# Attention phase of the fused cross-attention and MoE kernel: PSUM banks 6 and 7 reassigned, query buffers split, and per-slot work reordered on TensorE, ScalarE and VectorE

A Trainium2 kernel in raw Bass, reviewed for correctness before it was run.

## The reference

~~~python
import numpy as np
import jax
import jax.numpy as jnp
def _softmax(x, axis=-1):
    return jax.nn.softmax(x, axis=axis)
def _gelu(x):
    return jax.nn.gelu(x, approximate=True)
def _silu(x):
    return jax.nn.silu(x)
def _sigmoid(x):
    return jax.nn.sigmoid(x)
def _layernorm(x, axis=-1, eps=1e-05):
    m = jnp.mean(x, axis=axis, keepdims=True)
    v = jnp.var(x, axis=axis, keepdims=True)
    return (x - m) / jnp.sqrt(v + eps)
def _scatter_add(tgt, idx, src, axis=0):
    return tgt.at[idx].add(src)
def _segment_sum(src, seg, n):
    return jax.ops.segment_sum(src, seg, n)
kernel_name = 'mk_xattn_ffn_d1_seqx_r4_cb5258'
def setup_inputs(seed: int=0):
    np.random.seed(seed)
    _w = jnp.asarray
    def _rec_inputs():
        import jax
        import jax.numpy as jnp
        _rk = jax.random.key(seed)
        x = 7.22e-05 + 1 * jax.random.normal(jax.random.fold_in(_rk, 1), (64, 128, 256), jnp.float32)
        _lenS = 128 - jax.random.randint(jax.random.fold_in(_rk, 7), (64,), 0, max(1, 128 // 4) + 1, jnp.int32)
        _lenS2 = 128 - jax.random.randint(jax.random.fold_in(_rk, 8), (64,), 0, max(1, 128 // 4) + 1, jnp.int32)
        _ctx_1024P = jax.random.normal(jax.random.fold_in(_rk, 11), (64, 16, 256), jnp.float32)
        _ctx_1024c = jax.random.dirichlet(jax.random.fold_in(_rk, 511), 0.3 * jnp.ones((16,), jnp.float32), (64, 128))
        _ctx_1024t = jnp.einsum('bsk,bkd->bsd', _ctx_1024c, _ctx_1024P)
        _ctx_1024t = _ctx_1024t * jax.lax.rsqrt(jnp.mean(jnp.square(_ctx_1024t)) + 1e-12) * 0.953939
        ctx_1024 = 4.13588e-05 + 0.999923 * (_ctx_1024t + 0.3 * jax.random.normal(jax.random.fold_in(_rk, 611), (64, 128, 256), jnp.float32))
        return (x, ctx_1024)
    x, ctx_1024 = _rec_inputs()
    def _L0_xattn_setup():
        import jax, jax.numpy as jnp
        import numpy as np
        import math
        B, S, D, H = (4, 512, 256, 16)
        DH = D // H
        def _split_heads(x):
            b, s, _ = x.shape
            return x.reshape(b, s, H, DH).transpose(0, 2, 1, 3)
        key = jax.random.key(seed)
        ks = jax.random.split(key, 12)
        sc = 1.0 / math.sqrt(D)
        return {'x_q': jax.random.normal(ks[0], (B, S, D), jnp.float32), 'x_kv': jax.random.normal(ks[1], (B, S, D), jnp.float32), 'W_q': jax.random.normal(ks[2], (D, D), jnp.float32) * sc, 'b_q': jnp.zeros((D,), jnp.float32), 'W_k': jax.random.normal(ks[3], (D, D), jnp.float32) * sc, 'b_k': jnp.zeros((D,), jnp.float32), 'W_v': jax.random.normal(ks[4], (D, D), jnp.float32) * sc, 'b_v': jnp.zeros((D,), jnp.float32), 'W_out': jax.random.normal(ks[5], (D, D), jnp.float32) * sc, 'b_out': jnp.zeros((D,), jnp.float32)}
    _L0_xattn_all = _L0_xattn_setup()
    _L0_xattn_in = {k: v for k, v in _L0_xattn_all.items() if k in ('W_q', 'b_q', 'W_k', 'b_k', 'W_v', 'b_v', 'W_out', 'b_out')}
    del _L0_xattn_all
    def _L0_ffn_setup():
        import jax, jax.numpy as jnp
        import numpy as np
        D = 256
        H = 512
        E = 8
        K = 2
        B, T = (4, 512)
        key = jax.random.key(seed)
        ks = jax.random.split(key, 7)
        s = 0.02
        return {'x': jax.random.normal(ks[0], (B, T, D), dtype=jnp.float32), 'W1': jax.random.normal(ks[1], (E, D, 2 * H), dtype=jnp.float32) * s, 'b1': jnp.zeros((E, 2 * H), dtype=jnp.float32), 'W2': jax.random.normal(ks[2], (E, H, D), dtype=jnp.float32) * s, 'b2': jnp.zeros((E, D), dtype=jnp.float32), 'Wr': jax.random.normal(ks[3], (D, E), dtype=jnp.float32) * s, 'br': jnp.zeros((E,), dtype=jnp.float32)}
    _L0_ffn_all = _L0_ffn_setup()
    _L0_ffn_in = {k: v for k, v in _L0_ffn_all.items() if k in ('W1', 'b1', 'W2', 'b2', 'Wr', 'br')}
    del _L0_ffn_all
    return {'x': x, 'ctx_1024': ctx_1024, 'L0_xattn_W_q': _L0_xattn_in['W_q'], 'L0_xattn_b_q': _L0_xattn_in['b_q'], 'L0_xattn_W_k': _L0_xattn_in['W_k'], 'L0_xattn_b_k': _L0_xattn_in['b_k'], 'L0_xattn_W_v': _L0_xattn_in['W_v'], 'L0_xattn_b_v': _L0_xattn_in['b_v'], 'L0_xattn_W_out': _L0_xattn_in['W_out'], 'L0_xattn_b_out': _L0_xattn_in['b_out'], 'L0_ffn_W1': _L0_ffn_in['W1'], 'L0_ffn_b1': _L0_ffn_in['b1'], 'L0_ffn_W2': _L0_ffn_in['W2'], 'L0_ffn_b2': _L0_ffn_in['b2'], 'L0_ffn_Wr': _L0_ffn_in['Wr'], 'L0_ffn_br': _L0_ffn_in['br']}
def reference(x, ctx_1024, L0_xattn_W_q, L0_xattn_b_q, L0_xattn_W_k, L0_xattn_b_k, L0_xattn_W_v, L0_xattn_b_v, L0_xattn_W_out, L0_xattn_b_out, L0_ffn_W1, L0_ffn_b1, L0_ffn_W2, L0_ffn_b2, L0_ffn_Wr, L0_ffn_br):
    import jax
    import jax.numpy as jnp
    def _L0_xattn_ref(x_q, x_kv, W_q, b_q, W_k, b_k, W_v, b_v, W_out, b_out):
        import jax, jax.numpy as jnp
        import numpy as np
        import math
        B, S, D, H = (4, 512, 256, 16)
        DH = D // H
        def _split_heads(x):
            b, s, _ = x.shape
            return x.reshape(b, s, H, DH).transpose(0, 2, 1, 3)
        q = x_q @ W_q.T + b_q
        k = x_kv @ W_k.T + b_k
        v = x_kv @ W_v.T + b_v
        qh, kh, vh = (_split_heads(q), _split_heads(k), _split_heads(v))
        scale = 1.0 / math.sqrt(DH)
        scores = jnp.einsum('bhqd,bhkd->bhqk', qh, kh) * scale
        attn = jax.nn.softmax(scores, axis=-1)
        ctx = jnp.einsum('bhqk,bhkd->bhqd', attn, vh)
        ctx = ctx.transpose(0, 2, 1, 3).reshape(x_q.shape[0], x_q.shape[1], D)
        return ctx @ W_out.T + b_out
    def _L0_ffn_ref(x, W1, b1, W2, b2, Wr, br):
        import jax, jax.numpy as jnp
        import numpy as np
        D = 256
        H = 512
        E = 8
        K = 2
        B, T = (4, 512)
        Bb, Tt, Dd = x.shape
        xf = x.reshape(-1, Dd)
        logits = xf @ Wr + br
        topk_val, topk_idx = jax.lax.top_k(logits, K)
        scores = jax.nn.softmax(topk_val, axis=-1)
        h = jnp.einsum('nd,edh->enh', xf, W1) + b1[:, None, :]
        a, g = jnp.split(h, 2, axis=-1)
        act = jax.nn.silu(a) * g
        out_e = jnp.einsum('enh,ehd->end', act, W2) + b2[:, None, :]
        out_ne = out_e.transpose(1, 0, 2)
        gathered = jnp.take_along_axis(out_ne, topk_idx[:, :, None], axis=1)
        out = jnp.sum(gathered * scores[:, :, None], axis=1)
        return out.reshape(Bb, Tt, Dd)
    x = x + _L0_xattn_ref(_layernorm(x, axis=-1), ctx_1024, L0_xattn_W_q, L0_xattn_b_q, L0_xattn_W_k, L0_xattn_b_k, L0_xattn_W_v, L0_xattn_b_v, L0_xattn_W_out, L0_xattn_b_out)
    x = x + _L0_ffn_ref(_layernorm(x, axis=-1), L0_ffn_W1, L0_ffn_b1, L0_ffn_W2, L0_ffn_b2, L0_ffn_Wr, L0_ffn_br)
    return x
_drawn_inputs = setup_inputs
def setup_inputs(seed=0):
    import zlib
    import numpy as np
    out = dict(_drawn_inputs(seed))
    spreads = {'L0_xattn_b_q': (0.0, 0.385),
     'L0_xattn_b_k': (0.0, 0.8),
     'L0_xattn_b_v': (0.0, 0.1),
     'L0_xattn_b_out': (0.0, 0.1),
     'L0_ffn_b1': (0.0, 0.8),
     'L0_ffn_b2': (0.0, 0.1),
     'L0_ffn_br': (0.0, 0.1)}
    factors = {'L0_ffn_W1': 3.476, 'L0_ffn_W2': 3.451}
    for name, (base, spread) in spreads.items():
        noise = np.random.default_rng([zlib.crc32(name.encode()), seed]).standard_normal(out[name].shape)
        drawn = base * np.exp(spread * noise) if base else spread * noise
        out[name] = jnp.asarray(drawn.astype(out[name].dtype))
    for name, factor in factors.items():
        out[name] = (out[name] * factor).astype(out[name].dtype)
    return out
~~~

## The kernel before

This version passed the check below.

Parts that the change does not touch are left out, as marked.

~~~python
from contextlib import ExitStack
import concourse.bass as bass
from concourse import mybir
F32 = mybir.dt.float32
F32R = mybir.dt.float32r
BF16 = mybir.dt.bfloat16
I32 = mybir.dt.int32
U32 = mybir.dt.uint32
ALU = mybir.AluOpType
ACT = mybir.ActivationFunctionType
AX_X = mybir.AxisListType.X
P = 128
D = 256
KC = D // P
H = 16
DH = D // H
E = 8
TOPK = 2
F = 512
FC = F // P
EPS = 1e-5
SCALE = DH ** -0.5
GB = 4
LB = 8
HC = 4
NCH = H // HC
ROW = 272
TOK, GATE = D, D + 1
EB = 2 * P
ET = EB // P
C_ID, C_TRI, C_ONE, C_I8, C_BASE, C_THR, C_BLK, C_T8, C_P, C_PAR, C_END = 0, 128, 256, 384, 392, 400, 464, 608, 672, 673, 675
C_BQ, C_BK, C_BV, C_WR, C_ALL = 675, 677, 679, 681, 700
DT = 32
def sizes(NB):
    T = NB * P
    REG = T + EB
    NBLK = (T * TOPK + E * (EB - 1)) // EB
    return T, REG, NBLK
def moe_layer(nc, x, ctxT, wqT, wkT, wvT, woT, bo, w1, b1, w2, b2, br, cst, out):
    NB = x.shape[0]
    T, REG, NBLK = sizes(NB)
    NI = NB // LB
    assert NB % LB == 0 and NI >= 3
    xs = nc.dram_tensor("routed_rows", (E * REG + EB, ROW), F32, kind="Internal").ap()
    outer = ExitStack()
    with outer:
        def sem(name):
            return outer.enter_context(nc.semaphore(name))
        bank = [outer.enter_context(nc.psum_tensor(f"bank{i}", [P, 512], F32)) for i in range(8)]
        consts = outer.enter_context(nc.sbuf_tensor("consts", [P, C_ALL], F32))
        cm = outer.enter_context(nc.sbuf_tensor("routed_before", [P, GB + 1, E], BF16))
        ones_bf = outer.enter_context(nc.sbuf_tensor("ones_bf", [P, P], BF16))
# ... lines 53 to 58 left out
def attention(nc, sem, bank, consts, ident, ones_bf, cm, s_const, s_carry, NB, NI, REG, xs,
              x, ctxT, wqT, wkT, wvT, woT, bo, br, cst, out):
    def real(t):
        return 0 <= t < NB
    def count(t, per=1, done=None):
        return t * per + (per if done is None else done)
    def groups(t, per=1):
# ... lines 66 to 68 left out
    with ExitStack() as ctx:
        def sb(name, shape, dt):
            return ctx.enter_context(nc.sbuf_tensor(name, shape, dt))
        w_in = sb("w_in", [P, 4, KC, D], F32)
        w_hi = sb("w_hi", [P, 4, KC, D], F32R)
        w_lo = sb("w_lo", [P, 4, KC, D], F32R)
        bke = sb("bk_by_parity", [P, KC, 2], F32)
        bob = sb("bo_rows", [P, D], F32)
        brb = sb("br_rows", [P, E], F32)
        wrs = consts[:, C_WR:C_WR + KC * E].rearrange("p (c e) -> p c e", c=KC)
        bqc, bkc, bvc = (consts[:, at:at + KC] for at in (C_BQ, C_BK, C_BV))
        tri_bf = sb("tri_bf", [P, P], BF16)
        id_bf = sb("id_bf", [P, P], BF16)
        mhalf = sb("minus_half", [P, 2], F32)
        zero = sb("zero", [P, 2], F32)
        x_in = sb("x_in", [P, LB, D], F32)
        c_in = sb("ctx_T", [P, 2, KC, GB * P], F32)
        xn = sb("xn", [P, LB, D], F32)
        st1 = sb("ln1_stats", [P, 2, 6], F32)
        mv1 = sb("ln1_mean_var", [P, 2, 2], F32)
        ve1 = sb("ln1_var_eps", [P, 2], F32)
        rs1 = sb("ln1_rstd", [P, 2], F32)
        nm1 = sb("ln1_minus_mean", [P, 2], F32)
        nb1 = sb("ln1_shift", [P, 2], F32)
        t_hi = sb("t_hi", [P, 2, 4, GB * P], F32R)
        t_lo = sb("t_lo", [P, 2, 4, GB * P], F32R)
        qT = sb("q_T", [P, 2, KC, GB * P], F32)
        kT = sb("k_T_by_parity", [P, 2, KC, 2, GB * P], F32)
        va = sb("v_ones", [P, LB, H, 32], F32)
        mx = sb("row_max", [P, 2, H], F32)
        nm = sb("minus_max", [P, 2, H], BF16)
        nmT = sb("minus_max_T", [2 * H, 2, P], BF16)
        nmr = sb("minus_max_rows", [P, 2, HC * P], BF16)
        pT = sb("probs_T", [P, NCH, 512], F32)
        ct = sb("ctx_by_token", [P, NCH, P // DT, DT], F32)
        rs = sb("recip_sum", [P, NCH, P // DT], F32)
# ... lines 105 to 164 left out
        def _(sp):
# ... lines 166 to 173 left out
            def before():
# ... lines 175 to 183 left out
                for dst, b in ((bob, bo), (brb, br)):
                    sp.dma_start(dst[:], b.rearrange("(o n) -> o n", o=1).to_broadcast([P, b.shape[0]])).then_inc(s_w, 16)
                for t in range(LB, LB + GB):
                    load_x(t)
                load_c(2)
            def slot(t):
                if real(t - 3):
                    sp.wait_ge(s_x2, count(t - 3))
                    sp.dma_start(out[(t - 3) * P:(t - 2) * P, :], x2[:, (t - 3) % 2, :]).then_inc(s_x2d[(t - 3) % 2], 16)
                if real(t - 1):
# ... lines 194 to 205 left out
            run(before, slot)
            sp.wait_ge(s_x2d[0], 16 * (NB // 2))
            sp.wait_ge(s_x2d[1], 16 * (NB // 2))
        @block.tensor
        def _(pe):
            mm = nc.tensor.matmul
            def split3(dst, a_hi, a_lo, b_hi, b_lo):
                n = len(a_hi)
                for c in range(n):
# ... lines 215 to 217 left out
                return last
            def to_T(t, bk):
                pe.wait_ge(s_xn, pairs(t))
                for c in range(KC):
                    last = nc.tensor.transpose(bk[:, c * P:(c + 1) * P], xn[:, t % LB, c * P:(c + 1) * P], ident)
                last.then_inc(s_xT, 1)
            def qk_proj(g, o, bk):
                par = g % 2
                if o == 0:
                    pe.wait_ge(s_xl, GB * (g + 1))
                if o == 2:
                    pe.wait_ge(s_clo, KC * (g + 1))
                w, c0, src = (0 if o < 2 else 1), (o % 2) * P, (0 if o < 2 else KC)
                split3(bk[:, :],
                       [w_hi[:, w, c, c0:c0 + P] for c in range(KC)], [w_lo[:, w, c, c0:c0 + P] for c in range(KC)],
                       [t_hi[:, par, src + c, :] for c in range(KC)], [t_lo[:, par, src + c, :] for c in range(KC)]
                       ).then_inc(s_qk, 1)
            def v_proj(t, bk):
                q, par = t % GB, (t // GB) % 2
                pe.wait_ge(s_clo, KC * (t // GB + 1))
                sl = slice(q * P, (q + 1) * P)
                split3(bk[:, 0:D],
                       [t_hi[:, par, KC + c, sl] for c in range(KC)], [t_lo[:, par, KC + c, sl] for c in range(KC)],
                       [w_hi[:, 2, c, :] for c in range(KC)], [w_lo[:, 2, c, :] for c in range(KC)]
                       ).then_inc(s_vm, 1)
            def scores(t):
                par, sl = (t // GB) % 2, slice((t % GB) * P, (t % GB + 1) * P)
                if t % GB == 0:
                    pe.wait_ge(s_ev, GB * (t // GB + 1))
                if real(t - 2):
                    pe.wait_ge(s_exp, count(t - 2, NCH))
                for c in range(KC):
                    for b in range(NCH):
                        rows = slice(32 * b, 32 * (b + 1))
                        last = mm(bank[b][:, c * 2 * P:(c + 1) * 2 * P].rearrange("p (e n) -> p e n", e=2),
                                  qT[rows, par, c, sl], kT[rows, par, c, :, sl], start=True, stop=True)
                        if c == KC - 1:
                            last.then_inc(s_s, 1)
            def scores_T(t):
                par, sl = (t // GB) % 2, slice((t % GB) * P, (t % GB + 1) * P)
                pe.wait_ge(s_mrow[t % 2], pairs(t, 32))
                if real(t + 1):
                    pe.wait_ge(s_mx, count(t + 1, NCH))
                else:
                    pe.wait_ge(s_exp, count(t - 1, NCH))
                for b in range(NCH):
                    mm(bank[b][:, :], ones_bf[32 * b:32 * b + 2, :], nmr[32 * b:32 * b + 2, t % 2, :], start=True, stop=False)
                for r in range(HC):
                    c, e = r // 2, r % 2
                    for b in range(NCH):
                        rows = slice(32 * b, 32 * (b + 1))
                        last = mm(bank[b][:, r * P:(r + 1) * P], kT[rows, par, c, e, sl], qT[rows, par, c, sl],
                                  start=False, stop=(r == HC - 1))
                        if r == HC - 1:
                            last.then_inc(s_st, 1)
            def pv(t, b):
                pe.wait_ge(s_exp, count(t, NCH, b + 1))
                if b == 0:
                    pe.wait_ge(s_v, count(t))
                    if real(t - 1):
                        pe.wait_ge(s_ct, count(t - 1))
# ... lines 279 to 286 left out
            def before():
# ... lines 288 to 293 left out
                for q in range(GB):
                    pe.wait_ge(s_xl, q + 1)
                    to_T(GB + q, bank[q])
                pe.wait_ge(s_wl, 4)
                for q in range(GB):
                    pe.wait_ge(s_ev, q + 1)
                    v_proj(q, bank[4 + q])
                pe.wait_ge(s_bvr, 1)
                pe.wait_ge(s_v, 2)
                for c in range(KC):
                    last = mm(bank[5][:, 0:D], ct[:, c].rearrange("p t m -> p (t m)"), w_in[:, 3, c, :],
                              start=(c == 0), stop=(c == KC - 1))
                last.then_inc(s_bvo, 1)
                pe.wait_ge(s_set, 1)
                pe.wait_ge(s_ones, 1)
                pe.wait_ge(s_v, GB)
                pe.wait_ge(s_xl, LB)
            def slot(t):
                q, g = t % GB, t // GB + 1
                if real(t):
                    scores(t)
                if real(t - 3):
                    pe.wait_ge(s_cl, count(t - 3))
                    pe.wait_ge(s_v, min(t + 4, NB))
                    split3(bank[7][:, 0:D], [ch[:, c, :] for c in range(KC)], [cl[:, c, :] for c in range(KC)],
                           [w_hi[:, 3, c, :] for c in range(KC)], [w_lo[:, 3, c, :] for c in range(KC)]
                           ).then_inc(s_out, 1)
                if real(t - 4):
                    pe.wait_ge(s_n2, count(t - 4))
                    pe.wait_ge(s_xl, min(t + 8, NB))
                    if real(t - 5):
                        pe.wait_ge(s_nT, count(t - 5))
                    for c in range(KC):
                        last = nc.tensor.transpose(bank[6][:, c * P:(c + 1) * P],
                                                   xr[:, (t - 4) % LB, c * P:(c + 1) * P], ident)
                    last.then_inc(s_t3, 1)
                if real(GB * g):
                    if real(t - 1):
                        pe.wait_ge(s_mT, count(t - 1))
                    else:
                        pe.wait_ge(s_bo, 1)
                    qk_proj(g, q, bank[5])
                if q == 1 and real(t - 9):
                    pe.wait_ge(s_carry, groups(t - 9, GB + 1))
                    pe.wait_ge(s_ct, min(t - 1, NB))
                    mm(bank[4][:, P:P + GB * E], tri_bf[:], mask[:].rearrange("p b e -> p (b e)"), start=True, stop=False)
                    mm(bank[4][:, P:P + GB * E], ones_bf[:], cm[:, 0:GB, :].rearrange("p b e -> p (b e)"),
                       start=False, stop=True).then_inc(s_rk, 1)
                if real(t - 4):
                    pe.wait_ge(s_nT, count(t - 4))
                    pe.wait_ge(s_ct, min(t - 1, NB))
                    if not real(t - 2) and real(t - 5):
                        pe.wait_ge(s_lgt, count(t - 5))
# ... lines 347 to 351 left out
                if real(t + 4):
                    if real(t - 3):
                        pe.wait_ge(s_x2, count(t - 3))
                    v_proj(t + 4, bank[7])
                if real(t):
                    pe.wait_ge(s_nm, count(t))
                    pe.wait_ge(s_ev, min(GB + t + 1, NB))
                    nc.tensor.transpose(bank[5][0:2 * H, 0:P // 2].bitcast(BF16),
                                        nm[:].rearrange("p t h -> p (t h)"), id_bf[:]).then_inc(s_mt, 1)
                if real(t - 1):
                    pv(t - 1, 0)
                    pv(t - 1, 1)
                if real(t + 8):
                    if real(t - 4):
                        pe.wait_ge(s_nT, count(t - 4))
                    pe.wait_ge(s_xl, t + 8)
                    to_T(t + 8, bank[6])
                if real(t - 1):
                    pv(t - 1, 2)
                    pv(t - 1, 3)
            run(before, slot)
        @block.scalar
        def _(act):
            def xT_hi(t, bk):
                q, par = t % GB, (t // GB) % 2
                act.wait_ge(s_xT, count(t))
                if q == 0 and real(t - LB):
                    act.wait_ge(s_qk, GB * (t // GB - 1))
                nc.scalar.activation(t_hi[:, par, 0:KC, q * P:(q + 1) * P],
                                     bk[:, 0:D].rearrange("p (c n) -> p c n", c=KC), ACT.Copy).then_inc(s_xh, 1)
            def ctx_hi(g, c):
                act.wait_ge(s_ldc[g % 2], (g // 2 + 1) * 16)
                act.wait_ge(s_vm, GB * (g - 1))
                nc.scalar.activation(t_hi[:, g % 2, KC + c, :], c_in[:, g % 2, c, :], ACT.Copy).then_inc(s_chi, 1)
            def qk_out(g, o, bk):
                par, c = g % 2, o % 2
                act.wait_ge(s_qk, GB * g + o + 1)
                if o == 0 and g >= 2:
                    act.wait_ge(s_st, GB * (g - 1) * NCH)
                if o < 2:
                    nc.scalar.activation(qT[:, par, c, :], bk[:, :], ACT.Identity, bias=bqc[:, c:c + 1]).then_inc(s_ev, 1)
                else:
                    for e in range(2):
                        last = nc.scalar.activation(kT[:, par, c, e, :], bk[:, :], ACT.Identity,
                                                    bias=bke[:, c, e:e + 1], scale=consts[:, C_PAR + e:C_PAR + e + 1])
                    last.then_inc(s_ev, 1)
            def v_rows(t, bk):
                act.wait_ge(s_vm, count(t))
                if real(t - LB):
                    act.wait_ge(s_pv, count(t - LB, NCH))
                nc.scalar.activation(va[:, t % LB, :, 0:DH], bk[:, 0:D].rearrange("p (h d) -> p h d", h=H),
                                     ACT.Copy).then_inc(s_v, 1)
            def ln1_norm(t):
                act.wait_ge(s_rs1, pairs(t))
# ... lines 406 to 410 left out
                last.then_inc(s_xn, 1)
            def exps(t, b):
                act.wait_ge(s_st, count(t, NCH, b + 1))
                if real(t - 1):
                    act.wait_ge(s_pv, count(t - 1, NCH, b + 1))
                nc.scalar.activation(pT[:, b, :], bank[b][:, :], ACT.Exp, scale=SCALE).then_inc(s_exp, 1)
            def w_part_hi(n):
                act.wait_ge(s_wn[n], 16)
                nc.scalar.activation(w_hi[:, n], w_in[:, n], ACT.Copy).then_inc(s_wh, 1)
            def before():
                for n, w in enumerate((wqT, wkT, wvT, woT)):
# ... lines 422 to 432 left out
                act.wait_ge(s_bke, 1)
                for o in range(4):
                    qk_out(0, o, bank[4 + o])
                for q in range(GB):
                    xT_hi(GB + q, bank[q])
                act.wait_ge(s_ones, 1)
                for q in range(GB):
                    v_rows(q, bank[4 + q])
                ln1_norm(LB)
                act.wait_ge(s_chi, 2 * KC)
            def slot(t):
                q, g = t % GB, t // GB + 1
                if real(t - 4):
                    act.wait_ge(s_rs2, count(t - 4))
                    if real(t - 4 - LB):
                        act.wait_ge(s_free, count(t - 4 - LB))
                    nc.scalar.activation(xr[:, (t - 4) % LB, 0:D], x2[:, t % 2, :], ACT.Identity,
                                         bias=nb2[:, t % 2:t % 2 + 1], scale=rs2[:, t % 2:t % 2 + 1]).then_inc(s_n2, 1)
                if t % 2 == 1 and real(t + 9):
                    ln1_norm(t + 9)
                if real(t - 4):
                    act.wait_ge(s_t3, count(t - 4))
                    if real(t - 5):
                        act.wait_ge(s_lg, count(t - 5))
                    nc.scalar.activation(nT[:].rearrange("p c n -> p (c n)"), bank[6][:, 0:D], ACT.Copy).then_inc(s_nT, 1)
                if real(GB * g):
                    qk_out(g, q, bank[5])
                if q == 0 and real(t - 8):
                    act.wait_ge(s_gd, groups(t - 8))
                    nc.scalar.activation(ge[:], gd[:], ACT.Exp).then_inc(s_ge, 1)
                if real(t - 1):
                    exps(t - 1, 0)
                    exps(t - 1, 1)
                if real(t + 4):
                    v_rows(t + 4, bank[7])
                if real(t):
                    act.wait_ge(s_mt, count(t))
                    if real(t - 2):
                        act.wait_ge(s_mrow[t % 2], pairs(t - 2, 32))
                    nc.scalar.activation(nmT[:, t % 2, :], bank[5][0:2 * H, 0:P // 2].bitcast(BF16),
                                         ACT.Copy).then_inc(s_mT, 1)
                if real(t - 1):
                    exps(t - 1, 2)
                if real(t - 2):
                    act.wait_ge(s_cT, count(t - 2))
                    if real(t - 3):
                        act.wait_ge(s_out, count(t - 3))
                    nc.scalar.activation(ch[:], cT[:], ACT.Copy).then_inc(s_ch, 1)
                if real(t - 1):
                    exps(t - 1, 3)
                if real(t + 8):
                    xT_hi(t + 8, bank[6])
                if q % 2 == 0 and real(GB * (g + 1)):
                    ctx_hi(g + 1, q // 2)
            run(before, slot)
        @block.vector
        def _(dve):
            V = nc.vector
            def ln1_stats(t):
                n = pairs(t)
                for h in range(2):
# ... lines 494 to 500 left out
                dve.wait_ge(s_mv1, 2 * n)
                V.tensor_scalar(ve1[:], mv1[:, :, 1], EPS, None, ALU.add).then_inc(s_ve1, 1)
            def xT_lo(t, bk):
                q, par = t % GB, (t // GB) % 2
                dve.wait_ge(s_xh, count(t))
                V.tensor_tensor(t_lo[:, par, 0:KC, q * P:(q + 1) * P], bk[:, 0:D].rearrange("p (c n) -> p c n", c=KC),
                                t_hi[:, par, 0:KC, q * P:(q + 1) * P].bitcast(F32), ALU.subtract).then_inc(s_xl, 1)
            def maxima(t, b):
                dve.wait_ge(s_s, count(t, NCH, b + 1))
                V.tensor_reduce(mx[:, t % 2, HC * b:HC * (b + 1)], bank[b][:, :].rearrange("p (h k) -> p h k", h=HC),
                                AX_X, ALU.max).then_inc(s_mx, 1)
# ... lines 512 to 520 left out
            def onehots(t):
# ... lines 522 to 530 left out
                dve.wait_ge(s_oh, n)
                V.tensor_tensor(mask[:], oh[:, :, 0, :], oh[:, :, 1, :], ALU.add).then_inc(s_mask, 1)
            def carry(t, q):
                if q == 0:
                    dve.wait_ge(s_mask, groups(t))
                    V.tensor_copy(cm[:, 0, :], cm[:, GB, :]).then_inc(s_carry, 1)
                dve.wait_ge(s_carry, groups(t, GB + 1) - (GB - q))
                V.tensor_tensor(cm[:, q + 1, :], cm[:, q, :], mask[:, q, :], ALU.add).then_inc(s_carry, 1)
            def gates(t, step):
                n = groups(t)
                if step == 0:
                    dve.wait_ge(s_ge, n)
                    V.tensor_scalar(gden[:], ge[:], 1.0, None, ALU.add).then_inc(s_gden, 1)
                if step == 1:
                    dve.wait_ge(s_gden, n)
                    V.reciprocal(g12[:, :, 0], gden[:]).then_inc(s_g1, 1)
                if step == 2:
                    dve.wait_ge(s_g1, n)
                    V.tensor_tensor(g12[:, :, 1], g12[:, :, 0], ge[:], ALU.mult).then_inc(s_g2, 1)
                if step == 3:
                    dve.wait_ge(s_g2, n)
                    for k in range(TOPK):
                        V.tensor_tensor(gg[:, :, k, :], oh[:, :, k, :], g12[:, :, k:k + 1].to_broadcast([P, GB, E]),
                                        ALU.mult).then_inc(s_gg, 1)
            def ranks(t):
                dve.wait_ge(s_rk, groups(t))
                V.tensor_tensor(tpos[:], bank[4][:, P:P + GB * E].rearrange("p (b e) -> p b e", b=GB),
                                consts[:, C_BASE:C_BASE + E].rearrange("p (o e) -> p o e", o=1).to_broadcast([P, GB, E]),
                                ALU.add).then_inc(s_tp, 1)
            def dests(t):
                n = groups(t)
                dve.wait_ge(s_tp, n)
                for k in range(TOPK):
                    V.tensor_tensor(dsel[:, :, k, :], oh[:, :, k, :], tpos[:], ALU.mult).then_inc(s_dsel, 1)
            def dest_sums(t):
                n = groups(t)
                dve.wait_ge(s_dsel, TOPK * n)
                V.tensor_reduce(dstf[:], dsel[:], AX_X, ALU.add).then_inc(s_dstf, 1)
            def row_ends(t):
                n = groups(t)
# ... lines 571 to 579 left out
            def w_part_lo(n):
                dve.wait_ge(s_wh, n + 1)
                V.tensor_tensor(w_lo[:, n], w_in[:, n], w_hi[:, n].bitcast(F32), ALU.subtract).then_inc(s_wl, 1)
            def before():
                V.memset(mhalf[:], -0.5)
                V.memset(zero[:], 0.0).then_inc(s_zro, 1)
                V.memset(cm[:, GB, :], 0.0)
                V.memset(ones_bf[:], 1.0)
# ... lines 588 to 615 left out
                dve.wait_ge(s_bvo, 1)
                V.tensor_tensor(bob[:], bob[:], bank[5][:, 0:D], ALU.add).then_inc(s_bo, 1)
            def slot(t):
                q = t % GB
                if real(t - 2):
                    dve.wait_ge(s_pv, count(t - 2, NCH))
                    V.transpose(ct[:].rearrange("p b t m -> p (b t m)"), bank[4][:, :]).then_inc(s_ct, 1)
                if real(t):
                    for b in range(NCH):
                        maxima(t, b)
                    dve.wait_ge(s_mx, count(t, NCH))
                    if real(t - 1):
                        dve.wait_ge(s_mt, count(t - 1))
                    V.tensor_scalar(nm[:, 0, :], mx[:, t % 2, :], -1.0, None, ALU.mult).then_inc(s_nmh, 1)
                if real(t - 2):
                    dve.wait_ge(s_ct, count(t - 2))
                    V.reciprocal(rs[:], ct[:, :, :, DH]).then_inc(s_rs, 1)
                if real(t):
                    dve.wait_ge(s_nmh, count(t))
                    V.scalar_tensor_tensor(nm[:, 1, :], mx[:, t % 2, :], -1.0, nm[:, 0, :], ALU.mult,
                                           ALU.subtract).then_inc(s_nm, 1)
                u = t - 3
                if real(u):
                    dve.wait_ge(s_out, count(u))
                    dve.wait_ge(s_xb, count(u))
                    if real(u - 2):
                        dve.wait_ge(s_n2, count(u - 2))
                        dve.wait_ge(s_x2d[u % 2], pairs(u - 2, 16))
                    V.tensor_tensor(x2[:, u % 2, :], bank[7][:, 0:D], xrb[:, u % 2, :], ALU.add).then_inc(s_x2, 1)
                if real(t - 2):
                    dve.wait_ge(s_rs, count(t - 2))
# ... lines 647 to 651 left out
                if real(u):
                    dve.wait_ge(s_x2, count(u))
                    V.bn_stats(st2[:], x2[:, u % 2, :]).then_inc(s_st2, 1)
                if real(t - 2):
                    dve.wait_ge(s_cn, count(t - 2))
                    if real(t - 3):
                        dve.wait_ge(s_cl, count(t - 3))
                    V.transpose(cT[:].rearrange("p c n -> p (c n)"), cn[:].rearrange("p c t k m -> p (c t k m)")).then_inc(s_cT, 1)
                if real(t - 4):
                    dve.wait_ge(s_lg, count(t - 4))
                    V.tensor_tensor(lg[:, (t - 4) % LB, :], bank[4][:, 0:E], brb[:], ALU.add).then_inc(s_lgt, 1)
                if q == 1 and real(t - 9):
                    ranks(t - 9)
# ... lines 665 to 670 left out
                if real(u):
                    dve.wait_ge(s_mv2, count(u))
                    if real(u - 1):
                        dve.wait_ge(s_rs2, count(u - 1))
                    V.tensor_scalar(ve2[:], mv2[:, u % 2, 1:2], EPS, None, ALU.add).then_inc(s_ve2, 1)
                if q == 1 and real(t - 9):
                    dest_sums(t - 9)
# ... lines 678 to 683 left out
                    carry(t - 8, 0)
                    gates(t - 8, 0)
                    carry(t - 8, 1)
                    gates(t - 8, 1)
                    carry(t - 8, 2)
                if t % 2 == 0 and real(t + 10):
                    ln1_stats(t + 10)
                if q == 0 and real(t - 8):
                    carry(t - 8, 3)
                if real(t + 8):
                    xT_lo(t + 8, bank[6])
            run(before, slot)
        @block.gpsimd
        def _(pool):
            G = nc.gpsimd
            def rstd(s_ve, s_pr, s_done, n, ve, mean, half, minus, rstd, shift):
                pool.wait_ge(s_ve, n)
                G.tensor_tensor(minus, zero[:, 0:half], mean, ALU.subtract).then_inc(s_pr, 1)
                G.tensor_tensor(rstd, ve, mhalf[:, 0:half], ALU.pow).then_inc(s_pr, 1)
                pool.wait_ge(s_pr, 2 * n)
                G.tensor_tensor(shift, minus, rstd, ALU.mult).then_inc(s_done, 1)
            def rstd1(t):
                n = pairs(t)
# ... lines 707 to 716 left out
            def scatter(t):
                for k in range(TOPK):
                    G.indirect_dma_start(out=xs[:, :],
                                         out_offset=bass.IndirectOffsetOnAxis(
                                             ap=dsti[:, (t // GB) % 2, t % GB, k:k + 1], axis=0),
                                         in_=xr[:, t % LB, :], in_offset=None).then_inc(s_sc, 16)
            def ctx_first(g):
                pool.wait_ge(s_ldc[g % 2], 16)
# ... lines 725 to 741 left out
            def slot(t):
                q, g = t % GB, t // GB + 1
                if real(t - 2):
                    u = t - 2
                    pool.wait_ge(s_ldr[u % 2], pairs(u, 16))
                    if real(u - 2):
                        pool.wait_ge(s_x2, count(u - 2))
                    G.tensor_tensor(xrb[:, u % 2, :], xres[:, u % 2, :], bob[:], ALU.add).then_inc(s_xb, 1)
                if real(t - 11):
                    free_rows(t - 11)
# ... lines 752 to 762 left out
                if real(t - 2):
                    pool.wait_ge(s_ch, count(t - 2))
                    if real(t - 3):
                        pool.wait_ge(s_out, count(t - 3))
                    G.tensor_tensor(cl[:], cT[:], ch[:].bitcast(F32), ALU.subtract).then_inc(s_cl, 1)
                if t % 2 == 0 and real(t + 10):
                    rstd1(t + 10)
                if t == NB + GB + 1:
                    pool.wait_ge(s_route, NB // GB)
                    for b in range(NB - GB, NB):
                        scatter(b)
            run(before, slot)
            pool.wait_ge(s_sc, 16 * TOPK * NB)
def experts(nc, sem, bank, consts, ident, ones_bf, cm, T, REG, NBLK, xs, w1, b1, w2, b2, out):
    U = 4
    NT = NBLK
    NI = -(-NT // U)
    NTH = T // EB
    HM = FC // 2
    with ExitStack() as ctx:
        def sb(name, shape, dt):
            return ctx.enter_context(nc.sbuf_tensor(name, shape, dt))
# ... lines 785 to 841 left out
        def real(i, u):
            return not isinstance(i, int) or 0 <= i * U + u < NT
        def n(i, u, per=1, done=None):
            return i * (U * per) + (u * per + (per if done is None else done))
        def n2(i, u):
# ... lines 847 to 890 left out
        def _(pe):
            mm = nc.tensor.matmul
            def first():
                mm(bank[0][:, 0:E], ones_bf[:], cm[:, GB, :], start=True, stop=True).then_inc(s_cnt, 1)
                pe.wait_ge(s_b1l, 16)
                nc.tensor.transpose(bank[5][:, 0:E * 2 * FC], b1r[:], ident[0:E * 2 * FC, 0:E * 2 * FC]).then_inc(s_b1t, 1)
                to_T(0, 0)
            def to_T(i, u):
                pe.wait_ge(s_ld[u % 2], n2(i, u))
                if real(i, u - 1):
                    pe.wait_ge(s_xl, n(i, u - 1))
                for c in range(KC):
                    for t in range(ET):
                        last = nc.tensor.transpose(bank[4][:, c * EB + t * P:c * EB + (t + 1) * P],
                                                   xb[:, u % 2, t, c * P:(c + 1) * P], ident)
                last.then_inc(s_xT, 1)
            def up(i, u, bk, half, side):
                k = u % 2
                for m in range(HM):
# ... lines 910 to 916 left out
            def down(i, u, e):
                pe.wait_ge(s_al, n(i, u, 2))
                for t in range(ET):
# ... lines 920 to 922 left out
                    for c in range(FC):
# ... lines 924 to 927 left out
                        mm(dst, l, w2h[:, bass.ds(at, D)], start=False, stop=False)
                    mm(dst, sel3[:], bp[:, bass.ds(e * D, D)], start=False, stop=True).then_inc(s_y, 1)
            def expert(i, u):
                return pe.value_load(tab[0:1, 0, bass.ds(blk(i, u), 1)], min_val=0, max_val=E - 1)
            def slot(i, u):
                pe.wait_ge(s_xl, n(i, u))
                pe.wait_ge(s_w1l, n(i, u, KC))
                for half in range(2):
# ... lines 936 to 952 left out
        def _(act):
            def first():
                for e in range(E):
                    act.wait_ge(s_w2[e], 16)
                    nc.scalar.activation(w2h[:, e * FC * D:(e + 1) * FC * D], w2r[:, e, :], ACT.Copy).then_inc(s_w2h, 1)
                act.wait_ge(s_pad, 1)
                idle_rows(act, range(E // 2))
# ... lines 960 to 962 left out
            def w1_hi(i, u):
# ... lines 964 to 966 left out
                for c in range(KC):
                    nc.scalar.activation(w1h[:, u % 2, c, :], w1r[:, u % 2, c, :], ACT.Copy).then_inc(s_w1h, 1)
            def x_hi(i, u):
                act.wait_ge(s_xT, n(i, u))
                if real(i, u - 2):
                    act.wait_ge(s_g, n(i, u - 2, 2))
                nc.scalar.activation(xh[:, u % 2].rearrange("p c n -> p (c n)"), bank[4][:, :], ACT.Copy).then_inc(s_xh, 1)
            def silu(i, u, half):
                act.wait_ge(s_a, n(i, u, 2, half + 1))
                act.wait_ge(s_meta, n(i, u))
                for m in range(HM):
# ... lines 978 to 980 left out
                    nc.scalar.activation(sa[:, c, :], bank[2 * half][:, m * EB:(m + 1) * EB], ACT.Silu,
                                         bias=b1c[:, u % 2, c:c + 1]).then_inc(s_sa, 1)
            def act_hi(i, u, half):
                act.wait_ge(s_ac, n(i, u, FC, HM * (half + 1)))
                if real(i, u - 2):
                    act.wait_ge(s_y, n(i, u - 2, ET))
                sl = slice(HM * half, HM * (half + 1))
                nc.scalar.activation(ah[:, u % 2, sl, :], ac[:, sl, :], ACT.Copy).then_inc(s_ah, 1)
            def slot(i, u):
                if real(i, u + 1):
# ... lines 991 to 999 left out
        def _(dve):
            V = nc.vector
# ... lines 1002 to 1051 left out
            def first():
                for e in range(E):
                    dve.wait_ge(s_w2h, e + 1)
                    sl = slice(e * FC * D, (e + 1) * FC * D)
                    V.tensor_tensor(w2l[:, sl], w2r[:, e, :], w2h[:, sl].bitcast(F32), ALU.subtract).then_inc(s_w2l, 1)
                w1_lo(0, 0)
                dve.wait_ge(s_b1, 1)
# ... lines 1059 to 1074 left out
            def x_lo(i, u):
                dve.wait_ge(s_xh, n(i, u))
                V.tensor_tensor(xl[:, u % 2].rearrange("p c n -> p (c n)"), bank[4][:, :],
                                xh[:, u % 2].rearrange("p c n -> p (c n)").bitcast(F32), ALU.subtract).then_inc(s_xl, 1)
            def mult(i, u, half):
                dve.wait_ge(s_g, n(i, u, 2, half + 1))
                if real(i, u - 1):
                    dve.wait_ge(s_ah, n(i, u - 1, 2, half + 1))
                for m in range(HM):
                    c = HM * half + m
                    dve.wait_ge(s_sa, n(i, u, FC, c + 1))
                    V.scalar_tensor_tensor(ac[:, c, :], bank[2 * half + 1][:, m * EB:(m + 1) * EB],
                                           b1c[:, u % 2, FC + c:FC + c + 1], sa[:, c, :], ALU.add, ALU.mult).then_inc(s_ac, 1)
            def act_lo(i, u, half):
                dve.wait_ge(s_ah, n(i, u, 2, half + 1))
# ... lines 1090 to 1092 left out
            def gate(i, u):
# ... lines 1094 to 1096 left out
                for t in range(ET):
                    dve.wait_ge(s_y, n(i, u, ET, t + 1))
                    V.tensor_scalar(yg[:, u % 2, t, :], bank[6 + t][:, 0:D], gt[:, u % U, t:t + 1], None,
                                    ALU.mult).then_inc(s_yg, 1)
            def slot(i, u):
                if real(i, u + 1):
# ... lines 1103 to 1115 left out
        def _(pool):
            nc.gpsimd.memset(bp[:].bitcast(U32), 0).then_inc(s_bz, 1)
            def slot(i, u):
                for t in range(ET):
# ... lines 1120 to 1123 left out
                    nc.gpsimd.indirect_dma_start(out=out[:, :],
                                                 out_offset=bass.IndirectOffsetOnAxis(ap=tk[:, u % U, t:t + 1], axis=0),
                                                 in_=yg[:, u % 2, t, :], in_offset=None, compute_op=ALU.add).then_inc(s_add, 16)
            turns(pool, lambda: None, slot, lambda i, u: None)
            pool.wait_ge(s_add, 16 * ET * NT)
_INS = ["x", "ctx_1024", "L0_xattn_W_q", "L0_xattn_W_k", "L0_xattn_W_v", "L0_xattn_W_out", "L0_xattn_b_out",
        "L0_ffn_W1", "L0_ffn_b1", "L0_ffn_W2", "L0_ffn_b2", "L0_ffn_br"]
_TRANSPOSED = ("L0_xattn_W_q", "L0_xattn_W_k", "L0_xattn_W_v", "L0_xattn_W_out")
def shape_constants(NB):
    import numpy as np
    T, REG, NBLK = sizes(NB)
# ... lines 1135 to 1149 left out
def kernel(**inputs):
# ... lines 1151 to 1155 left out
    NB = inputs["x"].shape[0]
# ... lines 1157 to 1168 left out
    for name, a in laid.items():
        arrays[f"in_{name}"] = a
        args.append(nc.dram_tensor(f"in_{name}", a.shape, mybir.dt.from_np(a.dtype), kind="ExternalInput").ap())
    args.append(nc.dram_tensor("out_rows", (NB * P + EB, D), F32, kind="ExternalOutput").ap())
# ... lines 1173 to 1176 left out
~~~

## The change

The change shortens waits between engines in the software-pipelined attention phase. Bank 6 is given to the x transposes alone, which now run one block further ahead (`to_T(t + 9, bank[6])`). The router's transposes move into bank 7, next to the output and V projections. The first query half gets three buffers, so its eviction no longer waits for the previous block's transposed scores. ScalarE runs all four exponentials back to back before its `nmT`, `ch`, `v_rows` and `xT_hi` copies, and VectorE forms the negated maxima with a two-input op and the `xT_lo` residual earlier in the slot.

~~~diff
--- before.py
+++ after.py
@@ -79,9 +79,9 @@
         bqc, bkc, bvc = (consts[:, at:at + KC] for at in (C_BQ, C_BK, C_BV))
         tri_bf = sb("tri_bf", [P, P], BF16)
         id_bf = sb("id_bf", [P, P], BF16)
         mhalf = sb("minus_half", [P, 2], F32)
-        zero = sb("zero", [P, 2], F32)
+        zero = sb("zero", [P, H], F32)
         x_in = sb("x_in", [P, LB, D], F32)
         c_in = sb("ctx_T", [P, 2, KC, GB * P], F32)
         xn = sb("xn", [P, LB, D], F32)
         st1 = sb("ln1_stats", [P, 2, 6], F32)
@@ -91,9 +91,10 @@
         nm1 = sb("ln1_minus_mean", [P, 2], F32)
         nb1 = sb("ln1_shift", [P, 2], F32)
         t_hi = sb("t_hi", [P, 2, 4, GB * P], F32R)
         t_lo = sb("t_lo", [P, 2, 4, GB * P], F32R)
-        qT = sb("q_T", [P, 2, KC, GB * P], F32)
+        qT0 = sb("q_T0", [P, 3, GB * P], F32)
+        qT1 = sb("q_T1", [P, 2, GB * P], F32)
         kT = sb("k_T_by_parity", [P, 2, KC, 2, GB * P], F32)
         va = sb("v_ones", [P, LB, H, 32], F32)
         mx = sb("row_max", [P, 2, H], F32)
         nm = sb("minus_max", [P, 2, H], BF16)
@@ -240,22 +241,24 @@
                        [t_hi[:, par, KC + c, sl] for c in range(KC)], [t_lo[:, par, KC + c, sl] for c in range(KC)],
                        [w_hi[:, 2, c, :] for c in range(KC)], [w_lo[:, 2, c, :] for c in range(KC)]
                        ).then_inc(s_vm, 1)
             def scores(t):
-                par, sl = (t // GB) % 2, slice((t % GB) * P, (t % GB + 1) * P)
+                g, par, sl = t // GB, (t // GB) % 2, slice((t % GB) * P, (t % GB + 1) * P)
+                q_T = (qT0[:, g % 3, sl], qT1[:, g % 2, sl])
                 if t % GB == 0:
                     pe.wait_ge(s_ev, GB * (t // GB + 1))
                 if real(t - 2):
                     pe.wait_ge(s_exp, count(t - 2, NCH))
                 for c in range(KC):
                     for b in range(NCH):
                         rows = slice(32 * b, 32 * (b + 1))
                         last = mm(bank[b][:, c * 2 * P:(c + 1) * 2 * P].rearrange("p (e n) -> p e n", e=2),
-                                  qT[rows, par, c, sl], kT[rows, par, c, :, sl], start=True, stop=True)
+                                  q_T[c][rows, :], kT[rows, par, c, :, sl], start=True, stop=True)
                         if c == KC - 1:
                             last.then_inc(s_s, 1)
             def scores_T(t):
-                par, sl = (t // GB) % 2, slice((t % GB) * P, (t % GB + 1) * P)
+                g, par, sl = t // GB, (t // GB) % 2, slice((t % GB) * P, (t % GB + 1) * P)
+                q_T = (qT0[:, g % 3, sl], qT1[:, g % 2, sl])
                 pe.wait_ge(s_mrow[t % 2], pairs(t, 32))
                 if real(t + 1):
                     pe.wait_ge(s_mx, count(t + 1, NCH))
                 else:
@@ -265,9 +268,9 @@
                 for r in range(HC):
                     c, e = r // 2, r % 2
                     for b in range(NCH):
                         rows = slice(32 * b, 32 * (b + 1))
-                        last = mm(bank[b][:, r * P:(r + 1) * P], kT[rows, par, c, e, sl], qT[rows, par, c, sl],
+                        last = mm(bank[b][:, r * P:(r + 1) * P], kT[rows, par, c, e, sl], q_T[c][rows, :],
                                   start=False, stop=(r == HC - 1))
                         if r == HC - 1:
                             last.then_inc(s_st, 1)
             def pv(t, b):
@@ -307,33 +310,36 @@
                 pe.wait_ge(s_set, 1)
                 pe.wait_ge(s_ones, 1)
                 pe.wait_ge(s_v, GB)
                 pe.wait_ge(s_xl, LB)
+                to_T(LB, bank[6])
             def slot(t):
                 q, g = t % GB, t // GB + 1
                 if real(t):
                     scores(t)
-                if real(t - 3):
-                    pe.wait_ge(s_cl, count(t - 3))
-                    pe.wait_ge(s_v, min(t + 4, NB))
-                    split3(bank[7][:, 0:D], [ch[:, c, :] for c in range(KC)], [cl[:, c, :] for c in range(KC)],
-                           [w_hi[:, 3, c, :] for c in range(KC)], [w_lo[:, 3, c, :] for c in range(KC)]
-                           ).then_inc(s_out, 1)
                 if real(t - 4):
                     pe.wait_ge(s_n2, count(t - 4))
-                    pe.wait_ge(s_xl, min(t + 8, NB))
-                    if real(t - 5):
-                        pe.wait_ge(s_nT, count(t - 5))
+                    pe.wait_ge(s_v, min(t + 4, NB))
+                    if real(t - 4):
+                        pe.wait_ge(s_x2, count(t - 4))
                     for c in range(KC):
-                        last = nc.tensor.transpose(bank[6][:, c * P:(c + 1) * P],
+                        last = nc.tensor.transpose(bank[7][:, c * P:(c + 1) * P],
                                                    xr[:, (t - 4) % LB, c * P:(c + 1) * P], ident)
                     last.then_inc(s_t3, 1)
                 if real(GB * g):
                     if real(t - 1):
                         pe.wait_ge(s_mT, count(t - 1))
                     else:
                         pe.wait_ge(s_bo, 1)
                     qk_proj(g, q, bank[5])
+                if real(t - 3):
+                    pe.wait_ge(s_cl, count(t - 3))
+                    pe.wait_ge(s_v, min(t + 4, NB))
+                    if real(t - 4):
+                        pe.wait_ge(s_nT, count(t - 4))
+                    split3(bank[7][:, 0:D], [ch[:, c, :] for c in range(KC)], [cl[:, c, :] for c in range(KC)],
+                           [w_hi[:, 3, c, :] for c in range(KC)], [w_lo[:, 3, c, :] for c in range(KC)]
+                           ).then_inc(s_out, 1)
                 if q == 1 and real(t - 9):
                     pe.wait_ge(s_carry, groups(t - 9, GB + 1))
                     pe.wait_ge(s_ct, min(t - 1, NB))
                     mm(bank[4][:, P:P + GB * E], tri_bf[:], mask[:].rearrange("p b e -> p (b e)"), start=True, stop=False)
@@ -360,13 +366,11 @@
                                         nm[:].rearrange("p t h -> p (t h)"), id_bf[:]).then_inc(s_mt, 1)
                 if real(t - 1):
                     pv(t - 1, 0)
                     pv(t - 1, 1)
-                if real(t + 8):
-                    if real(t - 4):
-                        pe.wait_ge(s_nT, count(t - 4))
-                    pe.wait_ge(s_xl, t + 8)
-                    to_T(t + 8, bank[6])
+                if real(t + 9):
+                    pe.wait_ge(s_xl, t + 9)
+                    to_T(t + 9, bank[6])
                 if real(t - 1):
                     pv(t - 1, 2)
                     pv(t - 1, 3)
             run(before, slot)
@@ -385,12 +389,15 @@
                 nc.scalar.activation(t_hi[:, g % 2, KC + c, :], c_in[:, g % 2, c, :], ACT.Copy).then_inc(s_chi, 1)
             def qk_out(g, o, bk):
                 par, c = g % 2, o % 2
                 act.wait_ge(s_qk, GB * g + o + 1)
-                if o == 0 and g >= 2:
+                if o == 0 and g >= 3:
+                    act.wait_ge(s_st, GB * (g - 2) * NCH)
+                if o > 0 and g >= 2:
                     act.wait_ge(s_st, GB * (g - 1) * NCH)
                 if o < 2:
-                    nc.scalar.activation(qT[:, par, c, :], bk[:, :], ACT.Identity, bias=bqc[:, c:c + 1]).then_inc(s_ev, 1)
+                    dst = qT0[:, g % 3, :] if o == 0 else qT1[:, g % 2, :]
+                    nc.scalar.activation(dst, bk[:, :], ACT.Identity, bias=bqc[:, c:c + 1]).then_inc(s_ev, 1)
                 else:
                     for e in range(2):
                         last = nc.scalar.activation(kT[:, par, c, e, :], bk[:, :], ACT.Identity,
                                                     bias=bke[:, c, e:e + 1], scale=consts[:, C_PAR + e:C_PAR + e + 1])
@@ -438,8 +445,9 @@
                 act.wait_ge(s_ones, 1)
                 for q in range(GB):
                     v_rows(q, bank[4 + q])
                 ln1_norm(LB)
+                xT_hi(LB, bank[6])
                 act.wait_ge(s_chi, 2 * KC)
             def slot(t):
                 q, g = t % GB, t // GB + 1
                 if real(t - 4):
@@ -453,36 +461,32 @@
                 if real(t - 4):
                     act.wait_ge(s_t3, count(t - 4))
                     if real(t - 5):
                         act.wait_ge(s_lg, count(t - 5))
-                    nc.scalar.activation(nT[:].rearrange("p c n -> p (c n)"), bank[6][:, 0:D], ACT.Copy).then_inc(s_nT, 1)
+                    nc.scalar.activation(nT[:].rearrange("p c n -> p (c n)"), bank[7][:, 0:D], ACT.Copy).then_inc(s_nT, 1)
                 if real(GB * g):
                     qk_out(g, q, bank[5])
                 if q == 0 and real(t - 8):
                     act.wait_ge(s_gd, groups(t - 8))
                     nc.scalar.activation(ge[:], gd[:], ACT.Exp).then_inc(s_ge, 1)
                 if real(t - 1):
-                    exps(t - 1, 0)
-                    exps(t - 1, 1)
-                if real(t + 4):
-                    v_rows(t + 4, bank[7])
+                    for b in range(NCH):
+                        exps(t - 1, b)
                 if real(t):
                     act.wait_ge(s_mt, count(t))
                     if real(t - 2):
                         act.wait_ge(s_mrow[t % 2], pairs(t - 2, 32))
                     nc.scalar.activation(nmT[:, t % 2, :], bank[5][0:2 * H, 0:P // 2].bitcast(BF16),
                                          ACT.Copy).then_inc(s_mT, 1)
-                if real(t - 1):
-                    exps(t - 1, 2)
                 if real(t - 2):
                     act.wait_ge(s_cT, count(t - 2))
                     if real(t - 3):
                         act.wait_ge(s_out, count(t - 3))
                     nc.scalar.activation(ch[:], cT[:], ACT.Copy).then_inc(s_ch, 1)
-                if real(t - 1):
-                    exps(t - 1, 3)
-                if real(t + 8):
-                    xT_hi(t + 8, bank[6])
+                if real(t + 4):
+                    v_rows(t + 4, bank[7])
+                if real(t + 9):
+                    xT_hi(t + 9, bank[6])
                 if q % 2 == 0 and real(GB * (g + 1)):
                     ctx_hi(g + 1, q // 2)
             run(before, slot)
         @block.vector
@@ -625,16 +629,18 @@
                         maxima(t, b)
                     dve.wait_ge(s_mx, count(t, NCH))
                     if real(t - 1):
                         dve.wait_ge(s_mt, count(t - 1))
-                    V.tensor_scalar(nm[:, 0, :], mx[:, t % 2, :], -1.0, None, ALU.mult).then_inc(s_nmh, 1)
+                    V.scalar_tensor_tensor(nm[:, 0, :], mx[:, t % 2, :], -1.0, zero[:], ALU.mult, ALU.add).then_inc(s_nmh, 1)
                 if real(t - 2):
                     dve.wait_ge(s_ct, count(t - 2))
                     V.reciprocal(rs[:], ct[:, :, :, DH]).then_inc(s_rs, 1)
                 if real(t):
                     dve.wait_ge(s_nmh, count(t))
                     V.scalar_tensor_tensor(nm[:, 1, :], mx[:, t % 2, :], -1.0, nm[:, 0, :], ALU.mult,
                                            ALU.subtract).then_inc(s_nm, 1)
+                if real(t + 8):
+                    xT_lo(t + 8, bank[6])
                 u = t - 3
                 if real(u):
                     dve.wait_ge(s_out, count(u))
                     dve.wait_ge(s_xb, count(u))
@@ -689,10 +695,8 @@
                 if t % 2 == 0 and real(t + 10):
                     ln1_stats(t + 10)
                 if q == 0 and real(t - 8):
                     carry(t - 8, 3)
-                if real(t + 8):
-                    xT_lo(t + 8, bank[6])
             run(before, slot)
         @block.gpsimd
         def _(pool):
             G = nc.gpsimd
~~~

## The check

The check is the build for the chip, then a run in the instruction-level simulator with its race detector on. The run must end, and the outputs must be finite and agree with the reference within bounds. The ways it can end:

A. it passes
B. a data race: two accesses to the same memory (SBUF, PSUM or DRAM) that nothing orders, a PSUM bank conflict among them
C. a semaphore race: a wait that different increments can meet, or an increment or clear that is not ordered with a wait and can change what the wait sees
D. deadlock or hang: instructions wait on each other for ever, whether the build finds the cycle, the simulator stops, or the run times out
E. NaN or inf turns up in an output or on the way
F. wrong values: finite, but they differ from the reference by more than the check allows
G. a read of memory that was never written or still holds another tile's data, or an access out of bounds
H. the build refuses the kernel: no space, an operand or instruction that the hardware rules do not allow, or a check of the builder such as low-precision accumulation
I. the chip stops the program with an error

## The review, before the run

The slots use Python integers (`real(t)` compares them, `min(t + 4, NB)`), so `g % 3` is resolved at build time and the phase is unrolled.

**Query buffers.** `qk_out(g, 0)` overwrites group g-3 in `qT0` and waits for `s_st >= GB * (g - 2) * NCH`, which means every `scores_T` through block 4(g-2)-1. `qT1` and `kT` overwrite group g-2 behind `GB * (g - 1) * NCH`. For g=2, o=0 the third buffer is fresh. Safe. The extra SBUF is 2 KiB per partition; the visible tensors sum to roughly 140 KiB, so it should fit.

**`zero` and the negated maxima.** Shapes are [P, 16] on both inputs, and the value is unchanged. VectorE's memset reaches its own later read through Pool's `rstd1`, ScalarE's `ln1_norm`, TensorE's `to_T`, `xT_hi`, then VectorE's wait on `s_xh`. This assumes Pool waits on `s_zro` in code not shown.

**Bank 6.** The cycle is `to_T(t+9)`, then `xT_hi`, then `xT_lo`, then the next `to_T` behind `s_xl >= t + 9`. The first use, `to_T(LB, bank[6])`, follows `s_v >= GB`. Block counts on `s_xT`, `s_xh` and `s_xl` stay in order. `xT_hi(4m)` needs `s_qk >= 4(m-1)`, and the last such projection is earlier in the same slot. Safe.

**Deadlock.** VectorE's `xT_lo(t+8)` in slot t needs the end of ScalarE slot t-1. That needs TensorE slot t-1 (`v_proj(t+3)`, `to_T(t+8)`) and `x2(t-4)` from VectorE slot t-1. Every edge goes backward in slots or forward within one. The output projection waits on `s_nT(t-4)`, whose transposes precede it. No cycle found.

**Bank 7, steady state.** From slot 4 on:
- The router transpose waits on `s_v` and `s_x2`.
- The output projection waits on `s_nT(t-4)`.
- `v_proj(t+4)` waits on `s_x2(t-3)`.
- `v_rows` follows on `s_vm`.

Slot 3 has the output projection's `s_v >= 7` in front of `v_proj(7)`. This is closed.

**Bank 7, slots 1 and 2.** This place deserves the least trust. `v_proj(t + 4, bank[7])` is guarded only by `if real(t - 3): pe.wait_ge(s_x2, ...)`. The `s_v` waits sit under `real(t - 4)` and `real(t - 3)`. At t=1 and t=2 none of these is active.

- At t=1, TensorE writes `v_proj(5)` over bank 7, which `v_rows(4)` on ScalarE reads.
- Before the change this was ordered indirectly. ScalarE ran `v_rows(t + 4)` before the `nmT` copy, so `qk_proj`'s `pe.wait_ge(s_mT, count(t - 1))` implied that `v_rows(t + 3)` had finished.
- Now `v_rows` comes after `nmT` and `ch`, so `s_mT >= 1` says nothing about `v_rows(4)`.

Other TensorE waits before `v_proj(5)`:
- `s_ev >= 5` comes from `qk_out(1, 0)`, which is earlier on ScalarE.
- `s_xl >= 9` comes from `xT_lo(8)`, which depends on `xT_hi(8)` in `before`.
- `s_mrow[0] >= 32` descends from `nmT(0)`.
- `s_mx >= 8` is `maxima(1)`. VectorE's visible slot 0 work before it reaches back only to `xT_hi(8)`.
- `s_clo >= 4` is met by the initial context groups.

Waits that would cover it, such as `s_ev >= 6` at the `nm` transpose and `s_xl >= 10` at `to_T(10)`, come after `v_proj(5)`.

At t=2, `v_proj(6)` against `v_rows(5)` has the same gap. `s_exp >= 4` and `s_mT >= 2` both come from ScalarE work ahead of `v_rows(5)`, and `xT_lo(9)` reaches only `v_rows(4)`.

In time, ScalarE probably finishes long before, because `scores_T` waits on a DMA, so values would likely be right. The accesses are still unordered. They hit the same 256 columns of one PSUM bank, from two engines, one of them writing. The Trainium skill's PSUM page asks for semaphore guards per bank and quadrant. A hidden wait in lines 347 to 351 could rescue it, but that space fits the logits matmuls and the `scores_T` call.

**Numerics.** The arithmetic is unchanged, so wrong values would need a real overlap.

Chances: A 16%, B 72%, C 3%, D 4%, E 1%, F 1%, G 1%, H 1%, I 1%.

Forecast: B.

## The result

The version failed with a data race.

~~~text
PsumBankConflict: PSUM bank conflict (core 0): PE WRITE(bank7) and the earlier Activation READ(bank7) both use PSUM bank 7, partitions 0-31, and nothing orders them: the earlier instruction is Activation instruction #40 and engine PE is only synchronized with Activation instructions through #39. Two engines may not access one 2048-byte PSUM bank within the same 32-partition quadrant at the same time, reads included and whether or not their bytes overlap (here partitions 0-127 on Activation and 0-127 on PE): the bank is one single-ported RAM per partition and the hardware does not arbitrate. On trn2 the NEFF runs to completion and NRT reports TRAINIUM_NC_ERROR_TYPE_PSUM_COLLISION (NRT_EXEC_COMPLETED_WITH_ERR, code 1004), a colliding read can return corrupted data and a colliding Activation or DVE write is mostly dropped; measured for every pairing of a PE write, an Activation read or write and a DVE read or write in one block, clean across quadrants and across banks. Order the two with a semaphore wait, or put them on different banks. (neuron-cc's scheduler fences such pairs, in a pass concourse does not run; Tile serializes the accesses to each PSUM bank.)
Prior Instruction I-6867 : ACT Activation wait:S[v_proj_done]>=5 out=[dt.float32@v_ones_set+2048:[[4096, 128], [32, 16], [1, 16]]] in=[dt.float32@bank7_set:[[512, 128], [1, 256]], 0, 1, 0] func=ActivationFunctionType.Copy  update:S[v_done]++1
Current Instruction I-824 :  PE Matmult wait:S[ctx_lo_part]>=4 out=[dt.float32@bank7_set:[[512, 128], [1, 256]]] in=[dt.float32r@w_hi_set+1024:[[2048, 128], [1, 256]], dt.float32r@t_hi_set+3200:[[4096, 128], [1, 128]]] start_tensor_calc=True stop_tensor_calc=False tile_size=(128, 128) tile_position=(0, 0) 
~~~

## The repair

A later version passed the same check. Against the failing version:

~~~diff
--- before.py
+++ after.py
@@ -352,18 +352,20 @@
                         pe.wait_ge(s_lgt, count(t - 5))
                     for c in range(KC):
                         last = mm(bank[4][:, 0:E], nT[:, c, :], wrs[:, c, :], start=(c == 0), stop=(c == KC - 1))
                     last.then_inc(s_lg, 1)
                 if real(t - 1):
                     scores_T(t - 1)
                 if real(t + 4):
                     if real(t - 3):
                         pe.wait_ge(s_x2, count(t - 3))
+                    else:
+                        pe.wait_ge(s_v, t + 4)
                     v_proj(t + 4, bank[7])
                 if real(t):
                     pe.wait_ge(s_nm, count(t))
                     pe.wait_ge(s_ev, min(GB + t + 1, NB))
                     nc.tensor.transpose(bank[5][0:2 * H, 0:P // 2].bitcast(BF16),
                                         nm[:].rearrange("p t h -> p (t h)"), id_bf[:]).then_inc(s_mt, 1)
                 if real(t - 1):
                     pv(t - 1, 0)
                     pv(t - 1, 1)
~~~

## Why

The fault is in the guard around `v_proj(t + 4, bank[7])` on TensorE:

`if real(t - 3): pe.wait_ge(s_x2, count(t - 3))`

In slots 0, 1 and 2 that wait does not exist. The `s_v` waits higher in the slot, one new and one moved, sit under `real(t - 4)` and `real(t - 3)`, so they are absent there too.

The two instructions in the message can be placed from their operands.

- The prior one waits for `S[v_proj_done]>=5` and writes `v_ones_set+2048`. One block of `va` is H × 32 = 512 elements, so 2048 is block 4. This is `v_rows(4)`, which ScalarE issues in slot 0.
- The current one reads `t_hi_set+3200`. That is 2048 (parity 1) + 2 × 512 (first context chunk) + 128 (second block of the group), which is block 5. Its `S[ctx_lo_part]>=4` is KC × (5 // 4 + 1). This is the first matmul of `v_proj(5)`, in slot 1.

ScalarE's slot 0 now runs `qk_out(1, 0)`, the `nmT` copy, then `v_rows(4)`. TensorE reaches `v_proj(5)` in slot 1 through these waits: `s_mT >= 1`, then `s_mrow[0] >= 32` and `s_mx >= 8` inside `scores_T(0)`, then `s_clo >= 4`. The strongest knowledge of ScalarE among them is the `nmT` copy, the instruction just ahead of `v_rows(4)`. That fits the tool's words: the prior read is #40 and TensorE is "only synchronized with Activation instructions through #39".

The version before had no explicit wait at this place either. It was ordered by two indirect routes, and the change cut both.

- `v_rows(t + 4)` stood ahead of the `nmT` copy, so `s_mT >= 1` implied that `v_rows(4)` was done.
- `xT_hi(8)` ran in ScalarE's slot 0 after `v_rows(4)`. VectorE ended its slot 0 with `xT_lo(8)`, so `maxima(1)`, and with it `s_mx >= 8`, also implied it. Running the transposes one block ahead moved `xT_hi(8)` into `before`.

The repair is the added `else: pe.wait_ge(s_v, t + 4)`. `s_v` is raised once per `v_rows`, so the values are:

- Slot 0: `s_v >= 4`, already awaited at the end of `before`, so redundant.
- Slot 1: `s_v >= 5`, which covers `v_rows(4)` and the reported pair.
- Slot 2: `s_v >= 6`, which covers `v_rows(5)`.

From slot 3 on, the order is already there: the output projection in the same slot waits for `s_v >= min(t + 4, NB)`. This is a cure. TensorE now waits for the very read whose bank it overwrites. In slot 1 it adds no cycle: from TensorE's slots, `v_rows(4)` and the ScalarE work ahead of it need `qk_proj(1, 0)`, `v_proj(4)` and the `nm` transpose, all in slot 0. The later version also ran to its end.

The rest of the change stayed as it was and the later version passed. The query buffer split, the `zero` operand and the rewritten `nm` step touch neither bank 7 nor any of the waits listed above, so by reading they have no part in this failure.

Not settled: the run names only the slot 1 pair. That `v_proj(6)` against `v_rows(5)` was also unordered comes from reading, with some VectorE lines left out, and no run reports it. Nor is it shown whether the two accesses overlap in simulated time, or what values the failing version would have given.

## On a chip

Yes if the two overlap in time: the Trainium skill's PSUM page says a TensorE write against a ScalarE read in one bank and quadrant is not arbitrated, ends with status 1004, and can return wrong data to the reader. A write that lands before the read would also hand `v_rows(4)` the values of block 5. How often the timing would allow either is not shown.

## The review in hindsight

The review was right and named the exact pair: "At t=1, TensorE writes `v_proj(5)` over bank 7, which `v_rows(4)` on ScalarE reads." What decided it was treating the first slots apart from the steady state. It noticed that TensorE's guards on bank 7 inside the slot hide behind `real(t - 3)` or `real(t - 4)`, and then went through other TensorE waits ahead of `v_proj(5)` and where they lead.

It left one doubt, "A hidden wait in lines 347 to 351 could rescue it". The context printed with the repair shows all five of those lines, and they are the logits matmuls and the `scores_T` call, as it guessed.

One small gap: "Before the change this was ordered indirectly" names only the `s_mT` route. The old code had a second route, through `xT_hi(8)`, `xT_lo(8)` and `maxima(1)` to `s_mx >= 8`. The review checked where that path now leads, but did not say that moving `xT_hi(8)` into `before` is what cut it. The forecast does not suffer from this.

## What to carry to other kernels

When instructions are reordered within an engine, a wait on one of them may have been vouching for another that used to stand in front of it. For each reused PSUM bank, list the waits that precede the overwrite and, for each other engine that uses the bank, the last instruction that each wait proves. Do this separately for the first trips of a software pipeline, where waits under `if real(t - k)` vanish. Check that in every trip some wait proves that the reader has finished; the repair's `else` branch adds one, on the reader's own semaphore, for slots 0 to 2.
